# A change to a kernel

A Trainium2 kernel in raw Bass. Each change is traced through the code before it is run; then its result is given, and at the end why.

## The reference

~~~python
import numpy as np
import jax
import jax.numpy as jnp
def _softmax(x, axis=-1):
    return jax.nn.softmax(x, axis=axis)
def _gelu(x):
    return jax.nn.gelu(x, approximate=True)
def _silu(x):
    return jax.nn.silu(x)
def _sigmoid(x):
    return jax.nn.sigmoid(x)
def _layernorm(x, axis=-1, eps=1e-05):
    m = jnp.mean(x, axis=axis, keepdims=True)
    v = jnp.var(x, axis=axis, keepdims=True)
    return (x - m) / jnp.sqrt(v + eps)
def _scatter_add(tgt, idx, src, axis=0):
    return tgt.at[idx].add(src)
def _segment_sum(src, seg, n):
    return jax.ops.segment_sum(src, seg, n)
kernel_name = 'mk_cond_resid_d2_seqx_r2_b3b03e'
def setup_inputs(seed: int=0):
    np.random.seed(seed)
    _w = jnp.asarray
    def _rec_inputs():
        import jax
        import jax.numpy as jnp
        _rk = jax.random.key(seed)
        x = 7.22e-05 + 1 * jax.random.normal(jax.random.fold_in(_rk, 1), (8, 512, 512), jnp.float32)
        _lenS = 512 - jax.random.randint(jax.random.fold_in(_rk, 7), (8,), 0, max(1, 512 // 4) + 1, jnp.int32)
        _lenS2 = 512 - jax.random.randint(jax.random.fold_in(_rk, 8), (8,), 0, max(1, 512 // 4) + 1, jnp.int32)
        fside_BxSxS_0 = 4.13588e-05 + 0.999923 * jax.random.normal(jax.random.fold_in(_rk, 11), (8, 512, 512), jnp.float32)
        itok_B_18_1004 = jax.random.randint(jax.random.fold_in(_rk, 12), (8,), 18, 1005, jnp.int32)
        itok_B_0_7 = jax.random.randint(jax.random.fold_in(_rk, 13), (8,), 0, 8, jnp.int32)
        return (x, fside_BxSxS_0, itok_B_18_1004, itok_B_0_7)
    x, fside_BxSxS_0, itok_B_18_1004, itok_B_0_7 = _rec_inputs()
    def _L0_cond_setup():
        import jax, jax.numpy as jnp
        import numpy as np
        B, L1, L2, DIN, DOUT, H = (8, 512, 512, 512, 512, 16)
        DH = DOUT // H
        SCALE = 1.0 / np.sqrt(DH).astype(np.float32)
        key = jax.random.key(seed)
        ks = jax.random.split(key, 13)
        s = 0.02
        return {'seq1': jax.random.normal(ks[0], (B, L1, DIN), jnp.float32), 'seq2': jax.random.normal(ks[1], (B, L2, DIN), jnp.float32), 'seq_len1': jax.random.randint(ks[2], (B,), 1, L1 + 1, jnp.int32), 'Wq': jax.random.normal(ks[3], (DIN, DOUT), jnp.float32) * s, 'bq': jnp.zeros((DOUT,), jnp.float32), 'Wk': jax.random.normal(ks[4], (DIN, DOUT), jnp.float32) * s, 'bk': jnp.zeros((DOUT,), jnp.float32), 'Wv': jax.random.normal(ks[5], (DIN, DOUT), jnp.float32) * s, 'bv': jnp.zeros((DOUT,), jnp.float32), 'Wo': jax.random.normal(ks[6], (DOUT, DOUT), jnp.float32) * s, 'bo': jnp.zeros((DOUT,), jnp.float32), 'b_prev': jax.random.normal(ks[7], (1, 1, DIN), jnp.float32) * s, 'b_self': jax.random.normal(ks[8], (1, 1, DIN), jnp.float32) * s}
    _L0_cond_all = _L0_cond_setup()
    _L0_cond_in = {k: v for k, v in _L0_cond_all.items() if k in ('Wq', 'bq', 'Wk', 'bk', 'Wv', 'bv', 'Wo', 'bo', 'b_prev', 'b_self')}
    del _L0_cond_all
    def _L1_cond_setup():
        import jax, jax.numpy as jnp
        import numpy as np
        IN, HID, OUT, PART, E = (512, 2048, 512, 128, 8)
        B, N = (16, 1024)
        key = jax.random.key(seed)
        ks = jax.random.split(key, 8)
        s1 = 1.0 / np.sqrt(IN)
        s2 = 1.0 / np.sqrt(HID)
        return {'x': jax.random.normal(ks[0], (B, N, IN), dtype=jnp.float32), 'indices': jax.random.randint(ks[1], (B,), 0, E, dtype=jnp.int64), 'W1': jax.random.uniform(ks[2], (IN, HID), jnp.float32, -s1, s1), 'b1': jax.random.uniform(ks[3], (HID,), jnp.float32, -s1, s1), 'W2': jax.random.uniform(ks[4], (HID, OUT - PART), jnp.float32, -s2, s2), 'b2': jax.random.uniform(ks[5], (OUT - PART,), jnp.float32, -s2, s2), 'We': jax.random.uniform(ks[6], (E, HID, PART), jnp.float32, -s2, s2), 'be': jax.random.uniform(ks[7], (E, PART), jnp.float32, -s2, s2)}
    _L1_cond_all = _L1_cond_setup()
    _L1_cond_in = {k: v for k, v in _L1_cond_all.items() if k in ('W1', 'b1', 'W2', 'b2', 'We', 'be')}
    del _L1_cond_all
    return {'x': x, 'fside_BxSxS_0': fside_BxSxS_0, 'itok_B_18_1004': itok_B_18_1004, 'itok_B_0_7': itok_B_0_7, 'L0_cond_Wq': _L0_cond_in['Wq'], 'L0_cond_bq': _L0_cond_in['bq'], 'L0_cond_Wk': _L0_cond_in['Wk'], 'L0_cond_bk': _L0_cond_in['bk'], 'L0_cond_Wv': _L0_cond_in['Wv'], 'L0_cond_bv': _L0_cond_in['bv'], 'L0_cond_Wo': _L0_cond_in['Wo'], 'L0_cond_bo': _L0_cond_in['bo'], 'L0_cond_b_prev': _L0_cond_in['b_prev'], 'L0_cond_b_self': _L0_cond_in['b_self'], 'L1_cond_W1': _L1_cond_in['W1'], 'L1_cond_b1': _L1_cond_in['b1'], 'L1_cond_W2': _L1_cond_in['W2'], 'L1_cond_b2': _L1_cond_in['b2'], 'L1_cond_We': _L1_cond_in['We'], 'L1_cond_be': _L1_cond_in['be']}
def reference(x, fside_BxSxS_0, itok_B_18_1004, itok_B_0_7, L0_cond_Wq, L0_cond_bq, L0_cond_Wk, L0_cond_bk, L0_cond_Wv, L0_cond_bv, L0_cond_Wo, L0_cond_bo, L0_cond_b_prev, L0_cond_b_self, L1_cond_W1, L1_cond_b1, L1_cond_W2, L1_cond_b2, L1_cond_We, L1_cond_be):
    import jax
    import jax.numpy as jnp
    def _L0_cond_ref(seq1, seq2, seq_len1, Wq, bq, Wk, bk, Wv, bv, Wo, bo, b_prev, b_self):
        import jax, jax.numpy as jnp
        import numpy as np
        B, L1, L2, DIN, DOUT, H = (8, 512, 512, 512, 512, 16)
        DH = DOUT // H
        SCALE = 1.0 / np.sqrt(DH).astype(np.float32)
        b, l1, _ = seq1.shape
        l2 = seq2.shape[1]
        query = seq2 + b_self
        key = jnp.concatenate([seq1 + b_prev, seq2 + b_self], 1)
        value = jnp.concatenate([seq1, seq2], 1)
        q = (query @ Wq + bq).reshape(b, l2, H, DH).transpose(0, 2, 1, 3)
        k = (key @ Wk + bk).reshape(b, l1 + l2, H, DH).transpose(0, 2, 1, 3)
        v = (value @ Wv + bv).reshape(b, l1 + l2, H, DH).transpose(0, 2, 1, 3)
        score_prev = jnp.einsum('bhqd,bhkd->bhqk', q, k[:, :, :l1]) * SCALE
        score_self = (q * k[:, :, l1:]).sum(-1, keepdims=True) * SCALE
        mask = jnp.arange(l1)[None, :] < seq_len1[:, None]
        score_prev = jnp.where(mask[:, None, None, :], score_prev, -jnp.inf)
        score = jnp.concatenate([score_prev, score_self], -1)
        weights = jax.nn.softmax(score, axis=-1)
        attn = jnp.einsum('bhqk,bhkd->bhqd', weights[..., :-1], v[:, :, :l1])
        attn = attn + weights[..., -1:] * v[:, :, l1:]
        attn = attn.transpose(0, 2, 1, 3).reshape(b, l2, H * DH)
        return attn @ Wo + bo
    def _L1_cond_ref(x, indices, W1, b1, W2, b2, We, be):
        import jax, jax.numpy as jnp
        import numpy as np
        IN, HID, OUT, PART, E = (512, 2048, 512, 128, 8)
        B, N = (16, 1024)
        h = jax.nn.gelu(jnp.einsum('bni,ih->bnh', x, W1) + b1, approximate=False)
        shared_x = jnp.einsum('bnh,ho->bno', h, W2) + b2
        We_sel = We[indices]
        be_sel = be[indices]
        expert_x = jnp.einsum('bnh,bhp->bnp', h, We_sel) + be_sel[:, None, :]
        return jnp.concatenate([shared_x, expert_x], axis=-1)
    x = x + _L0_cond_ref(x, fside_BxSxS_0, itok_B_18_1004, L0_cond_Wq, L0_cond_bq, L0_cond_Wk, L0_cond_bk, L0_cond_Wv, L0_cond_bv, L0_cond_Wo, L0_cond_bo, L0_cond_b_prev, L0_cond_b_self)
    x = x + _L1_cond_ref(x, itok_B_0_7, L1_cond_W1, L1_cond_b1, L1_cond_W2, L1_cond_b2, L1_cond_We, L1_cond_be)
    return x
_drawn_inputs = setup_inputs
def setup_inputs(seed=0):
    import zlib
    import numpy as np
    out = dict(_drawn_inputs(seed))
    spreads = {'L0_cond_bq': (0.0, 0.8),
     'L0_cond_bk': (0.0, 2.0),
     'L0_cond_bv': (0.0, 0.705),
     'L0_cond_bo': (0.0, 0.306)}
    factors = {'fside_BxSxS_0': 8.0,
     'L0_cond_Wq': 8.0,
     'L0_cond_Wk': 8.0,
     'L0_cond_Wv': 3.721,
     'L0_cond_b_prev': 8.0,
     'L0_cond_b_self': 8.0,
     'L1_cond_b1': 21.333,
     'L1_cond_b2': 18.722,
     'L1_cond_be': 36.132}
    for name, (base, spread) in spreads.items():
        noise = np.random.default_rng([zlib.crc32(name.encode()), seed]).standard_normal(out[name].shape)
        drawn = base * np.exp(spread * noise) if base else spread * noise
        out[name] = jnp.asarray(drawn.astype(out[name].dtype))
    for name, factor in factors.items():
        out[name] = (out[name] * factor).astype(out[name].dtype)
    return out
~~~

## The kernel

This version passes the check below. Parts that the changes do not touch are left out, as marked.

~~~python
import concourse.bass as bass
from concourse import mybir
from contextlib import ExitStack
F32 = mybir.dt.float32
F32R = mybir.dt.float32r
I32 = mybir.dt.int32
ALU = mybir.AluOpType
ACT = mybir.ActivationFunctionType
AX = mybir.AxisListType
MASKED = -(2.0 ** 100)
DMA = 16
def cond_resid_program(nc, x, seq2, prev_len, expert, Wq, bq, Wk, bk, Wv, bv, Wo, bo, b_prev, b_self,
                       W1, b1, W2, b2, We, be, out):
    B, S, D = x.shape
    P = 128
    C = D // P
    DH = 32
    HG = P // DH
    H = D // DH
    HID = W1.shape[1]
    KH = HID // P
    CS = W2.shape[1] // P
    SCALE = float(DH) ** -0.5
    TILES = HG * C
    PAIR = TILES // 2
    SUMS = HG * (C - 1)
    KM = 3 * DH + 1
    KS = KM + 2
    QUAD = 32
# ... lines 30 to 35 stand in the diff
        return keep.enter_context(nc.semaphore(name))
    def wait(eng, s, n):
        if not isinstance(n, int) or n > 0:
            eng.wait_ge(s, n)
    def f(ap):
        return ap.bitcast(F32)
    with keep:
        ps_score = [keep.enter_context(nc.psum_tensor(f"ps_score{i}", [P, 512], F32)) for i in range(2)]
        ps_max = [keep.enter_context(nc.psum_tensor(f"ps_max{i}", [P, 512], F32)) for i in range(3)]
        ps_num = keep.enter_context(nc.psum_tensor("ps_num", [P, 512], F32))
        ps_proj = [keep.enter_context(nc.psum_tensor(f"ps_proj{i}", [P, 512], F32)) for i in range(2)]
        def sb(name, shape, dt=F32):
            return keep.enter_context(nc.sbuf_tensor(name, shape, dt))
        ident = sb("ident", [P, P], F32R)
# ... lines 50 to 56 left out
        def sb1(name, shape, dt=F32):
            return one.enter_context(nc.sbuf_tensor(name, shape, dt))
        w_hi = sb1("w_hi", [P, 3, C, D], F32R)
        w_lo = sb1("w_lo", [P, 3, C, D], F32R)
        in_hi = sb1("in_hi", [P, 2, C, S], F32R)
        in_lo = sb1("in_lo", [P, 2, C, S], F32R)
        parts = sb1("parts", [P, 4, S], F32R)
        k_lo, k_hi, q_hi, q_lo = (parts[:, n, :] for n in range(4))
        stacks = sb1("stacks", [P, 2, HG, 2, S], F32R)
        k_st, q_st = stacks[:, :, :, 0], stacks[:, :, :, 1]
        p_f = sb1("p_f", [P, TILES, S])
        before = one.enter_context(ExitStack())
# ... lines 69 to 74 left out
        w_raw = before.enter_context(nc.sbuf_tensor("w_raw", [P, 3, C, D], F32))
        before.close()
        v_st = sb1("v_st", [P, C, S])
        p_sum = sb1("p_sum", [P, HG, S])
        v2 = sb1("v2", [P, 4, S])
        num = sb1("num", [P, 2, S])
        spread = sb1("spread", [P, 2, S])
        own_rows, over_den_rows = spread[:, 0], spread[:, 1]
        raw = sb1("raw", [P, 4, S])
        turned = sb1("turned", [P, 4, S])
# ... lines 85 to 96 stand in the diff
        own_s1 = sb1("own_s1", [P, P])
        den = sb1("den", [P, P])
        own_s = (own_s0, own_s1)
        one.close()
        two = ExitStack()
        def sb2(name, shape, dt=F32):
            return two.enter_context(nc.sbuf_tensor(name, shape, dt))
# ... lines 104 to 140 left out
        masked = [[sem(f"masked{r}_{n}") for n in range(HG // 2)] for r in range(2)]
# ... lines 142 to 146 left out
        zeros_made = sem("zeros_made")
        den_ones_made = sem("den_ones_made")
# ... lines 149 to 156 left out
        v2_made = sem("v2_made")
        qk_f_made = sem("qk_f_made")
        v_made = sem("v_made")
        stacked = [[sem(f"stacked{r}_{j}") for j in range(HG)] for r in range(2)]
        max_mm, max_made = sem("max_mm"), sem("max_made")
        own_mm, own_made = sem("own_mm"), sem("own_made")
# ... lines 163 to 171 stand in the diff
        av_mm = sem("av_mm")
        ov_made = sem("ov_made")
        sum_made, den_mm = sem("sum_made"), sem("den_mm")
        den_made, num_made = sem("den_made"), sem("num_made")
        rden_made = sem("rden_made")
        attn_made = sem("attn_made")
# ... lines 178 to 203 left out
        def after(b, g, k):
            return b + (g + k) // C, (g + k) % C
# ... lines 206 to 217 left out
        def tiles_of_max(i):
            ends = (2, 4, 5, 7, 8, 10, 11, 13, 14, 15, TILES)
# ... lines 220 to 255 left out
        def first_max(t):
            return range(TILES * t // (3 * C), TILES * (t + 1) // (3 * C))
        def blocks(t, b, c, q):
            return t[bass.ds(b, 1)].rearrange("o (tb ti) f -> (o ti) tb f", ti=QUAD)[
# ... lines 260 to 265 left out
        m_s = ps_max[0][:, P:2 * P]
        ps_own = ps_max[1][:, 0:P]
        ps_den = ps_max[2][:, 0:P]
        ps_den_end = ps_score[0][:, 0:P]
        ps_hid = (ps_num, ps_max[2])
# ... lines 271 to 273 left out
        first_o = ps_proj + ps_max[0:2]
        ps_out = ps_score + ps_max[0:2]
        end_whole = (a_raw[:, 0], a_raw[:, 1], x_raw[:, :], x_t[:, :])
        @block.sync
        def _(sp):
# ... lines 279 to 289 left out
            def stack_pair(b, c, n):
                G, r = C * b + c, c % 2
                if n == 0:
                    wait(sp, q_lo_made, G + 1)
                    wait(sp, k_lo_made, G + 1)
                if c < 2:
                    wait(sp, score_mm, TILES * (G - 2) + place_of(C - 1, 2 * n + 1) + 1)
                    sp.dma_start(f(k_st[KM - 1:KM, r, 2 * n:2 * n + 2]), mask_dram[bass.ds(b, 1)]).then_inc(masked[r][n], DMA)
                for j in (2 * n, 2 * n + 1):
                    wait(sp, score_mm, TILES * (G - 2) + place_of(C - 1, j) + 1)
                    rows = slice(DH * j, DH * (j + 1))
                    for part, pair in enumerate((parts[rows, 1:3], parts[rows, 0:3:2], parts[rows, 1:4:2])):
                        sp.dma_start(f(stacks[DH * part:DH * (part + 1), r, j]), f(pair)).then_inc(stacked[r][j], DMA)
            def maxima(b, c, tiles):
                G, r = C * b + c, c % 2
                sp.wait_ge(m_lo_made, G + 1)
# ... lines 306 to 323 stand in the diff
                             num[:, c % 2]).then_inc(attn_stored[c % 2], DMA)
            def wide(n):
                if n < 4:
                    sp.wait_ge(turn_made, 2 * C * B)
                else:
# ... lines 329 to 333 left out
            def attended(b, c):
                wait(sp, a_lo_made, C * b + c - 1)
                wait(sp, sum_z_made, C * (b - 1))
                sp.dma_start(a_raw[:, c % 2], attn_dram[bass.ds(b, 1), c].rearrange("o p s -> (o p) s")).then_inc(a_landed[c % 2], DMA)
# ... lines 338 to 362 left out
            for n in range(HG // 2):
                stack_pair(0, 0, n)
            sp.wait_ge(ones_made[1], 1)
            for n in range(HG // 2):
                stack_pair(0, 1, n)
# ... lines 368 to 372 left out
            def batch(b, first, last):
                for g in range(C):
                    more = not (last and g >= 2)
# ... lines 376 to 384 left out
                    bound = not (last and g == C - 1)
                    if more:
                        stack_pair(*after(b, g, 2), 0)
                    if bound:
                        maxima(*after(b, g, 1), range(2))
                    if last and g == 3:
                        wide_late(EARLY)
                        wide_late(EARLY + 1)
                        wide_late(EARLY + 2)
                        attended(0, 3)
# ... lines 395 to 404 stand in the diff
                        for j in range(HG):
                            sp.wait_ge(stacked[1][j], stack_count(b, 3))
                        for r in range(2):
                            sp.wait_ge(attn_stored[r], 2 * DMA)
                        attended(0, 0)
# ... lines 410 to 412 left out
                    if bound:
                        own_weights(*after(b, g, 1))
                    if not (first and g < 2):
                        store(*after(b, g, -2))
            batches(sp, batch)
            def w2_piece(n):
                wait(sp, w2_lo_made, n - 1)
                sp.dma_start(w2_raw[:, n % 2], W2.rearrange("(k p) n -> p k n", p=P)[:, 2 * n:2 * n + 2]).then_inc(w2_landed[n % 2], DMA)
            def expert_weights(b, j):
                e = sp.value_load(ids[0:1, bass.ds(b, 1)], min_val=0, max_val=We.shape[0] - 1)
                src = We[bass.ds(e, 1)].rearrange("o (k p) n -> p (o k) n", p=P)[:, 4 * j:4 * j + 4]
                wait(sp, we_lo_made, 4 * b + j)
                sp.dma_start(we_raw[:, :, :], src).then_inc(we_landed, DMA)
            def expert_bias(b):
                e = sp.value_load(ids[0:1, bass.ds(b, 1)], min_val=0, max_val=be.shape[0] - 1)
                wait(sp, z_made, C * b)
                sp.dma_start(bias_2[:, CS:C], be[bass.ds(e, 1)].rearrange("o p -> p o"), allow_slow_non_contiguous=True).then_inc(be_landed, DMA)
            def keep_residual(b, c):
                sp.wait_ge(whole_made, C * b + c + 1)
                sp.dma_start(resid_dram[bass.ds(b, 1), c].rearrange("o p s -> (o p) s"), a_raw[:, c % 2]).then_inc(kept[c % 2], DMA)
            def fetch_residual(b, c):
# ... lines 434 to 436 left out
                sp.dma_start(a_raw[:, c % 2], resid_dram[bass.ds(b, 1), c].rearrange("o p s -> (o p) s")).then_inc(fetched[c % 2], DMA)
# ... lines 438 to 450 left out
            sp.wait_ge(av_mm, C * C * B)
            sp.wait_ge(sum_made, sums_of(C * B - 1, 1, HG - 1))
            expert_weights(0, 0)
            w2_piece(0)
            w2_piece(1)
# ... lines 456 to 463 stand in the diff
            for n in range(4, 6):
                w2_piece(n)
                wide_late(EARLY + n - 1)
            for r in range(2):
                sp.wait_ge(attn_stored[r], DMA * C * B // 2)
            attended(1, 0)
            attended(1, 1)
            w2_piece(6)
            wide_late(WIDE - 3)
            w2_piece(7)
            def rows(b, first, last):
# ... lines 475 to 511 left out
            batches(sp, rows)
# ... lines 513 to 515 left out
        def _(pool):
# ... lines 517 to 524 left out
            def own_value(b, c):
                G = C * b + c
                pool.wait_ge(ow_landed, HG * DMA * (G + 1))
                pool.wait_ge(v2_made, G + 1)
                pool.tensor_tensor(v2[:, c], v2[:, c], own_rows, ALU.mult).then_inc(ov_made, 1)
            def add_probabilities(b, g, n):
                G, (t, j) = C * b + g, added(n)
                i = place_of(t, j)
                pool.wait_ge(p_made, TILES * G + i + 1)
                if t == 1:
                    wait(pool, den_mm, G)
                    pool.tensor_tensor(p_sum[:, j], p_f[:, place_of(0, j)], p_f[:, i], ALU.add).then_inc(sum_made, 1)
                else:
                    pool.wait_ge(sum_made, sums_of(G, t - 1, j))
                    pool.tensor_tensor(p_sum[:, j], p_sum[:, j], p_f[:, i], ALU.add).then_inc(sum_made, 1)
# ... lines 540 to 542 left out
                pool.tensor_tensor(in_lo[:, at[0], at[1]], turned[:, j % 4], f(in_hi[:, at[0], at[1]]),
                                   ALU.subtract).then_inc(in_lo_made, 1)
            for j in range(2 * C):
                in_low(0, j)
            pool.wait_ge(w_lo_made, 3 * C)
            pool.wait_ge(bias_mm, 2)
# ... lines 549 to 555 stand in the diff
                        for n in range(SUMS // 2, SUMS):
                            add_probabilities(*after(b, g, -1), n)
                    if g == 1 and not last:
                        for j in range(C):
                            in_low(b + 1, j)
                    own_value(b, g)
# ... lines 562 to 573 left out
            def rows(b, first, last):
                for c in range(C if not last else 0):
                    add_residual(b, c)
            batches(pool, rows)
        @block.scalar
        def _(act):
            def weights_high(n):
                act.wait_ge(w_landed[n], DMA)
                for c in range(C):
                    act.copy(w_hi[:, n, c], w_raw[:, n, c]).then_inc(w_hi_made, 1)
            def in_high(b, j):
# ... lines 585 to 587 left out
                act.copy(in_hi[:, 1 - j // C, j % C], turned[:, j % 4]).then_inc(in_hi_made, 1)
# ... lines 589 to 596 left out
            def k_out(b, c):
                act.wait_ge(k_mm, C * b + c + 1)
                pb, pc = after(b, c, -1)
                for j in range(HG):
# ... lines 601 to 603 left out
            def v2_out(b, c):
                G = C * b + c
                act.wait_ge(v2_mm, G + 1)
                wait(act, num_made, G - 3)
                act.copy(v2[:, c], ps_proj[0][:, :]).then_inc(v2_made, 1)
            def v_out(b, t):
# ... lines 610 to 623 stand in the diff
                G, r = C * b + c, c % 2
                act.wait_ge(m_lo_made, G + 1)
                for t in tiles:
                    act.dma_start(f(q_st[KM:KM + 2, r, :, P * t:P * (t + 1)]),
                                  f(m_neg[DH * t:DH * t + 2 * HG, :])).then_inc(m_landed[r], DMA)
            def own_weight(b, c):
                G = C * b + c
# ... lines 631 to 636 stand in the diff
                wait(act, av_mm, C * (G - 1) + t + 1)
                wait(act, sum_made, sums_of(G - 1, max(t, 1), j))
                act.activation(p_f[:, i], ps_score[i % 2][:, :], ACT.Exp, scale=SCALE).then_inc(p_made, 1)
            def wide_high(n):
                if n < EARLY:
                    act.wait_ge(wide_landed[n % 4], DMA * (n // 4 + 1))
# ... lines 643 to 646 left out
                act.copy(wide_parts(n)[0], wide_buffer(n)).then_inc(wide_hi_made, 1)
# ... lines 648 to 658 left out
            act.wait_ge(bias_made, 1)
            k_out(0, 0)
            act.wait_ge(bias_made, 2)
            q_out(0, 0)
            weights_high(2)
            v2_out(0, 0)
# ... lines 665 to 671 stand in the diff
            v_out(0, 2)
            own_weight(0, 0)
            v_out(0, 3)
            def batch(b, first, last):
                for g in range(C):
                    nxt, nxt2 = after(b, g, 1), after(b, g, 2)
                    project = not (last and g >= 2)
# ... lines 679 to 691 stand in the diff
                            v_out(b, v_out_at[i])
                        if not last:
                            for j in in_hi_at.get((g, i), ()):
                                in_high(b + 1, j)
                        if i == k_at(g, first) and project:
                            k_out(*nxt2)
# ... lines 698 to 707 left out
            def w2_high(n):
                act.wait_ge(w2_landed[n % 2], DMA * (n // 2 + 1))
                if n == 0:
                    act.wait_ge(sum_made, sums_of(C * B - 1, 2, HG - 1))
                if n == 2:
                    act.wait_ge(den_mm, C * B)
                act.copy(w2_hi[:, 2 * n:2 * n + 2], w2_raw[:, n % 2]).then_inc(w2_hi_made, 1)
            def expert_high(b, j, first=False):
# ... lines 716 to 721 left out
                act.copy(we_hi[:, 4 * j:4 * j + 4], we_raw[:, :, :]).then_inc(we_hi_made, 1)
            def y_high(b, c, y=y_f):
# ... lines 724 to 726 left out
                act.copy(y_hi[:, c], y[:, :]).then_inc(y_hi_made, 1)
# ... lines 728 to 757 left out
            def rows(b, first, last):
# ... lines 759 to 785 left out
                        end_result(c, (2, 3))
            batches(act, rows)
        @block.vector
        def _(dve):
            dve.memset(sum_heads[:, :], 0.0).then_inc(zeros_made, 1)
            dve.memset(f(stacks[KM - 1:KS, 0]), 1.0).then_inc(ones_made[0], 1)
# ... lines 792 to 798 stand in the diff
            dve.tensor_copy(ident[:, :], ident_f[:, :]).then_inc(zeros_made, 1)
            dve.wait_ge(len_landed, DMA)
            dve.tensor_copy(len_f[:, :], len_i[:, :]).then_inc(zeros_made, 1)
            dve.tensor_copy(pos_f[:, :], pos_i[:, :]).then_inc(zeros_made, 1)
            dve.wait_ge(zeros_made, 1 + HG + 4)
            dve.tensor_scalar(mask[:, :], pos_f[:, :], len_f[:, 0:1], MASKED, ALU.is_ge, ALU.mult).then_inc(mask_made, 1)
# ... lines 805 to 820 left out
            def qk(b, c):
# ... lines 822 to 825 left out
                dve.scalar_tensor_tensor(out=qk_f[:, :], in0=ps_proj[1][:, :], scalar=bias[:, 2, c:c + 1],
                                         in1=q_f[:, :], op0=ALU.add, op1=ALU.mult).then_inc(qk_f_made, 1)
            def maximum(b, c, n):
                G = C * b + c
                dve.wait_ge(max_mm, TILES * G + n + 1)
                if n == 0:
# ... lines 832 to 837 stand in the diff
                dve.wait_ge(turn_mm, G + 1)
                dve.tensor_tensor(m_s, ps_max[0][:, 0:P], own_s[c % 2][:, :], ALU.max).then_inc(m_s_made, 1)
# ... lines 840 to 850 stand in the diff
                dve.tensor_tensor(own_s[c % 2][:, :], own_s[c % 2][:, :], m_s, ALU.subtract).then_inc(own_less_made, 1)
            def numerator(b, g):
                G = C * b + g
                dve.wait_ge(ov_made, G + 1)
                dve.wait_ge(av_mm, C * (G + 1))
                wait(dve, attn_stored[g % 2], DMA * (2 * b + g // 2))
                dve.tensor_tensor(num[:, g % 2], ps_num[:, :], v2[:, g], ALU.add).then_inc(num_made, 1)
            def denominator(b, g, ps=ps_den):
# ... lines 859 to 865 stand in the diff
                dve.wait_ge(den_made, G + 1)
                wait(dve, attn_made, G)
                dve.reciprocal(den[:, :], den[:, :]).then_inc(rden_made, 1)
            def wide_low(n):
                hi, lo = wide_parts(n)
# ... lines 871 to 887 left out
            def normalize(b, g):
                G, r = C * b + g, g % 2
                dve.wait_ge(over_den_landed, HG * DMA * (G + 1))
                dve.wait_ge(num_made, G + 1)
                dve.tensor_tensor(num[:, r], num[:, r], over_den_rows, ALU.mult).then_inc(attn_made, 1)
            def bias_sums(w):
                cols = ps_hid[w][:, 0:2 * C].rearrange("p (c s) -> p c s", s=2)
                for n, s in ((0, 1),) if w == 0 else ((1, 0), (2, 1)):
                    last = dve.tensor_tensor(bias[:, n, :], cols[:, :, s], b_qk[:, w, :], ALU.add)
# ... lines 897 to 911 left out
            weights_low(2, 2)
            for t in range(3 * C):
                for n in first_max(t):
                    maximum(0, 0, n)
                if t == 4:
# ... lines 917 to 922 stand in the diff
            own_less_max(0, 0)
            def batch(b, first, last):
                for g in range(C):
                    nxt, nxt2 = after(b, g, 1), after(b, g, 2)
                    project = not (last and g >= 2)
                    bound = not (last and g == C - 1)
                    started = not (first and g == 0)
                    for i in range(TILES):
# ... lines 931 to 936 stand in the diff
                        if i == k_at(g, first) + 1 and project:
                            k_low(*nxt2)
                        if i == q_at(g, first) + 1 and project:
                            q_low(*nxt2)
                        if i == 12 and started:
                            denominator(*after(b, g, -1))
                            if not (first and g < 2):
                                normalize(*after(b, g, -2))
                        if i == 12 and bound:
                            own_max(*nxt)
                            m_parts(*nxt)
                            own_less_max(*nxt)
                        if i == 13 and started:
                            one_over_den(*after(b, g, -1))
                            numerator(*after(b, g, -1))
# ... lines 952 to 1031 left out
            def rows(b, first, last):
# ... lines 1033 to 1073 left out
            batches(dve, rows)
        @block.tensor
        def _(pe):
            def three(ps, left, right, first, last):
                pe.matmul(ps, left[0], right[0], start=first, stop=False)
                pe.matmul(ps, left[0], right[1], start=False, stop=False)
                return pe.matmul(ps, left[1], right[0], start=False, stop=last)
            def bias_products(w):
# ... lines 1082 to 1084 left out
                for c in range(C):
                    at = 2 * c
                    for k in range(C):
                        mm = pe.matmul(ps_hid[w][:, at:at + 2], w_raw[:, w, k, P * c:P * (c + 1)], b_in[:, k, :],
                                       start=(k == 0), stop=(k == C - 1))
                mm.then_inc(bias_mm, 1)
# ... lines 1091 to 1095 left out
            def project(b, c, n, third):
                G = C * b + c
                ps = ps_proj[n % 2][:, :]
# ... lines 1099 to 1115 left out
                for k in range(C):
                    (l_hi, l_lo), (r_hi, r_lo) = weight(w, k, c), feature(s, k)
                    for left, right in ((l_hi, r_hi), (l_hi, r_lo), (l_lo, r_hi)):
                        if m // C == third:
                            mm = pe.matmul(ps, left, right, start=(m == 0), stop=(m == 3 * C - 1))
                        m += 1
                if third == 2:
                    mm.then_inc(done, 1)
            def values(b, t, third):
                ps = ps_proj[1 - t % 2][:, :]
# ... lines 1126 to 1134 left out
                for k in range(C):
                    l_hi, l_lo = in_hi[:, 1, k, keys], in_lo[:, 1, k, keys]
                    r_hi, r_lo = w_hi[:, 2, k], w_lo[:, 2, k]
                    for left, right in ((l_hi, r_hi), (l_hi, r_lo), (l_lo, r_hi)):
                        if m // C == third:
                            mm = pe.matmul(ps, left, right, start=(m == 0), stop=(m == 3 * C - 1))
                        m += 1
                if third == 2:
                    mm.then_inc(v_mm, 1)
            def max_tile(b, c, n):
# ... lines 1145 to 1148 left out
                wait(pe, max_made, TILES * G + n - 2)
# ... lines 1150 to 1156 left out
                pe.matmul(ps_max[n % 3][:, :], q_st[0:KM, r, j, P * t:P * (t + 1)], k_st[0:KM, r, j, :],
                          start=True, stop=True).then_inc(max_mm, 1)
            def own_scores(b, c):
                G = C * b + c
                pe.wait_ge(qk_f_made, G + 1)
                pe.wait_ge(max_made, TILES * (G + 1) - 2)
                for t in range(C):
                    mm = pe.matmul(ps_own[DH * t:DH * (t + 1), :], sum_heads[:, :], qk_f[:, P * t:P * (t + 1)],
# ... lines 1165 to 1173 stand in the diff
                T, r, (t, j) = TILES * (C * b + g) + i, g % 2, tile_at(i)
                if i == 0:
                    pe.wait_ge(m_landed[r], C * DMA * (2 * b + g // 2 + 1))
                wait(pe, p_made, T - 1)
                pe.matmul(ps_score[i % 2][:, :], k_st[0:KS, r, j, P * t:P * (t + 1)], q_st[0:KS, r, j, :],
                          start=True, stop=True).then_inc(score_mm, 1)
            def value_run(b, g):
# ... lines 1181 to 1184 left out
                for t in range(C):
                    for j in range(HG):
                        i, at = place_of(t, j), slice(DH * j, DH * (j + 1))
                        pe.wait_ge(p_made, TILES * G + i + 1)
                        mm = pe.matmul(ps_num[at, :], v_st[:, t, P * g + DH * j:P * g + DH * (j + 1)], p_f[:, i],
                                       start=(t == 0), stop=(t == C - 1))
                    mm.then_inc(av_mm, 1)
            def denominators(b, g, bound, ps=ps_den):
                G = C * b + g
                pe.wait_ge(sum_made, SUMS * (G + 1))
                if bound:
# ... lines 1196 to 1204 stand in the diff
            bias_products(1)
            for n, splits in zip(order, (1, 2, 2, 3)):
                if n == 0:
                    bias_products(0)
                pe.wait_ge(w_lo_made, C * splits)
                for third in range(3):
# ... lines 1211 to 1219 left out
            pe.wait_ge(den_ones_made, 2)
            def out_project(b, c, out=ps_proj):
# ... lines 1222 to 1224 left out
                for k in range(C):
                    mm = three(out[c % len(out)][:, :], (wo_hi[:, k, at], wo_lo[:, k, at]), (a_hi[:, k], a_lo[:, k]),
                               k == 0, k == C - 1)
                mm.then_inc(o_mm, 1)
# ... lines 1229 to 1236 left out
            def batch(b, first, last):
                for g in range(C):
                    nxt, nxt2 = after(b, g, 1), after(b, g, 2)
                    more = not (last and g >= 2)
                    bound = not (last and g == C - 1)
                    for i in range(TILES):
                        score_tile(b, g, i)
                        if bound:
                            for n in tiles_of_max(i):
                                max_tile(*nxt, n)
# ... lines 1247 to 1249 left out
                        for n in thirds_of(g, i, first) if more else ():
                            project(*nxt2, order[n // 3], n % 3)
                        if i == 11 and not (first and g == 0):
                            denominators(*after(b, g, -1), bound)
                        if i == 11 and bound:
                            own_scores(*nxt)
                            turn_max(*nxt)
# ... lines 1257 to 1260 left out
            def hidden(b, m, ks, first):
# ... lines 1262 to 1272 left out
                for k in ks:
                    if m < 2:
                        pe.wait_ge(y_lo_made, C * b + k + 1)
                    mm = three(ps_hid[m % 2][:, :], (w1_hi[:, k, at], w1_lo[:, k, at]), (y_hi[:, k], y_lo[:, k]),
                               k == 0, k == C - 1)
                if ks[-1] == C - 1:
                    mm.then_inc(h_mm, 1)
            def outputs(b, m, first):
# ... lines 1281 to 1285 left out
                for c in range(C):
# ... lines 1287 to 1292 left out
                    mm = three(ps_out[c][:, :], left, (h_hi[:, m % 2], h_lo[:, m % 2]), m == 0, m == KH - 1)
                mm.then_inc(out_mm, 1)
            def end_outputs():
                for m, c in ((KH - 2, 0), (KH - 2, 1), (KH - 1, 0), (KH - 1, 1),
# ... lines 1297 to 1301 left out
                    mm = three(ps_out[c][:, :], left, (h_hi[:, m % 2], h_lo[:, m % 2]), False, m == KH - 1)
                    if m == KH - 1:
                        mm.then_inc(end_mm, 1)
            def rows(b, first, last):
# ... lines 1306 to 1325 left out
            batches(pe, rows)
# ... lines 1327 to 1329 left out
def kernel(**inputs):
# ... lines 1331 to 1336 left out
    for name in _INS:
        a = _np.ascontiguousarray(inputs[name])
        arrays[f"in_{name}_dram"] = a
        args.append(nc.dram_tensor(f"in_{name}_dram", a.shape, _mybir.dt.from_np(a.dtype), kind="ExternalInput").ap())
    out = nc.dram_tensor("out_dram", inputs["x"].shape, _mybir.dt.float32, kind="ExternalOutput").ap()
# ... lines 1342 to 1344 left out
~~~

## The check

Each version is built for the chip and then run in the instruction-level simulator with its race detector on. The run must end, and the outputs must be finite and agree with the reference within bounds. A version can fail by a data race, a semaphore race, a deadlock, NaN or inf, wrong values, a read of memory that it has not written, or a refusal by the build. The simulator fills memory that was never written with NaN and refuses most reads of bytes that still belong to an earlier tile.

## Change 1, to the kernel above

~~~diff
--- before.py
+++ after.py
@@ -30,6 +30,8 @@
     assert (S, D, C, HG, H, KH, CS) == (512, 512, 4, 4, 16, 16, 3) and We.shape[2] == P
     attn_dram = nc.dram_tensor("attn_scratch", (B, C, P, S), F32, kind="Internal").ap()
     resid_dram = nc.dram_tensor("resid_scratch", (B, C, P, S), F32, kind="Internal").ap()
+    own_dram = nc.dram_tensor("own_scratch", (2, C, DH, P), F32, kind="Internal").ap()
+    den_dram = nc.dram_tensor("den_scratch", (C, DH, P), F32, kind="Internal").ap()
     mask_dram = nc.dram_tensor("mask_scratch", (B, 2, S), F32, kind="Internal").ap()
     keep = ExitStack()
     def sem(name):
@@ -85,12 +87,11 @@
         q_f = sb1("q_f", [P, S])
         qk_f = sb1("qk_f", [P, S])
         own_s0 = sb1("own_s0", [P, P])
-        m_hi = sb1("m_hi", [P, P], F32R)
         m_neg = sb1("m_neg", [P, P], F32R)
         less_hi = sb1("less_hi", [P, 1])
-        m_col = sb1("m_col", [P, C, 2 * HG])
+        m_col = sb1("m_col", [P, C, DH])
         sum_heads = sb1("sum_heads", [P, DH])
-        ones = sb1("ones", [P, DH])
+        ones = sb1("ones", [P, DH + HG - 1])
         bias = sb1("bias", [P, 3, C])
         b_in = sb1("b_in", [P, C, 2])
         b_qk = sb1("b_qk", [P, 2, C])
@@ -163,9 +164,10 @@
         turn_mm = sem("turn_mm")
         m_s_made, m_hi_made, m_lo_made = sem("m_s_made"), sem("m_hi_made"), sem("m_lo_made")
         m_landed = [sem(f"m_landed{r}") for r in range(2)]
-        m_twice = sem("m_twice")
+        m_rows = sem("m_rows")
         own_less_made, ow_made = sem("own_less_made"), sem("ow_made")
-        ow_landed = sem("ow_landed")
+        ow_stored, ow_landed = sem("ow_stored"), sem("ow_landed")
+        den_stored = sem("den_stored")
         over_den_landed = sem("over_den_landed")
         score_mm = sem("score_mm")
         p_made = sem("p_made")
@@ -306,18 +308,21 @@
                 for t in tiles:
                     sp.dma_start(f(q_st[KM:KM + 2, r, :, P * t:P * (t + 1)]),
                                  f(m_neg[DH * t:DH * t + 2 * HG, :])).then_inc(m_landed[r], DMA)
-            def rows_of(tile, t):
-                return bass.AP(tile[:, :].tensor, DH * t * P, [[P, HG], [0, DH], [1, P]])
             def own_weights(b, c):
                 G = C * b + c
-                sp.wait_ge(ow_made, G + 1)
-                for t in range(C):
-                    sp.dma_start(own_rows[:, P * t:P * (t + 1)], rows_of(own_s[c % 2], t)).then_inc(ow_landed, DMA)
+                sp.wait_ge(ow_stored, DMA * (G + 1))
+                for j in range(HG):
+                    sp.dma_start(own_rows[DH * j:DH * (j + 1), :].rearrange("k (t q) -> k t q", t=C),
+                                 own_dram[c % 2, :, j].partition_broadcast(DH)).then_inc(ow_landed, DMA)
+            def store_over_den():
+                sp.wait_ge(rden_made, C * B)
+                sp.wait_ge(over_den_landed, HG * DMA * (C * B - 1))
+                sp.dma_start(den_dram.rearrange("t k q -> (t k) q"), den[:, :]).then_inc(den_stored, DMA)
             def over_den(b, c):
-                G = C * b + c
-                sp.wait_ge(rden_made, G + 1)
-                for t in range(C):
-                    sp.dma_start(over_den_rows[:, P * t:P * (t + 1)], rows_of(den, t)).then_inc(over_den_landed, DMA)
+                sp.wait_ge(den_stored, DMA * (C * b + c + 1))
+                for j in range(HG):
+                    sp.dma_start(over_den_rows[DH * j:DH * (j + 1), :].rearrange("k (t q) -> k t q", t=C),
+                                 den_dram[:, j].partition_broadcast(DH)).then_inc(over_den_landed, DMA)
             def store(b, c):
                 wait(sp, attn_made, C * b + c + 1)
                 sp.dma_start(attn_dram[bass.ds(b, 1), c].rearrange("o p s -> (o p) s"),
@@ -395,10 +400,10 @@
                         residual(0, 1)
                         residual(0, 2)
                         residual(0, 3)
+                    if more:
+                        stack_pair(*after(b, g, 2), 1)
                     if not (first and g == 0):
                         over_den(*after(b, g, -1))
-                    if more:
-                        stack_pair(*after(b, g, 2), 1)
                     if last and g == 2:
                         for n in range(9, EARLY):
                             wide(n)
@@ -456,8 +461,9 @@
             expert_bias(0)
             w2_piece(2)
             expert_weights(0, 1)
+            store_over_den()
+            w2_piece(3)
             over_den(B - 1, C - 1)
-            w2_piece(3)
             store(B - 1, C - 2)
             store(B - 1, C - 1)
             expert_weights(0, 2)
@@ -549,7 +555,7 @@
             pool.wait_ge(mask_landed, 2 * DMA)
             pool.memset(ones[:, :], 0.0).then_inc(den_ones_made, 1)
             pool.wait_ge(den_ones_made, 1)
-            pool.memset(ones[:, C - 1:C], 1.0).then_inc(den_ones_made, 1)
+            pool.memset(ones[:, HG - 1:DH + HG - 1:HG], 1.0).then_inc(den_ones_made, 1)
             def batch(b, first, last):
                 for g in range(C):
                     if not (first and g == 0):
@@ -610,14 +616,10 @@
                 act.wait_ge(v_mm, C * b + t + 1)
                 wait(act, av_mm, C * C * b)
                 act.copy(v_st[:, t], ps_proj[1 - t % 2][:, :]).then_inc(v_made, 1)
-            def maxima_twice(b, c):
-                G = C * b + c
-                act.wait_ge(max_made, TILES * (G + 1))
-                act.copy(m_col[:, :, HG:2 * HG], m_col[:, :, 0:HG]).then_inc(m_twice, 1)
             def own_row(b, c):
                 G = C * b + c
                 act.wait_ge(own_mm, G + 1)
-                wait(act, ow_landed, HG * DMA * (G - 1))
+                wait(act, ow_stored, DMA * (G - 1))
                 wait(act, den_made, G - 1)
                 act.copy(own_s[c % 2][:, :], ps_own).then_inc(own_made, 1)
             def maxima(b, c, tiles):
@@ -631,6 +633,14 @@
                 act.wait_ge(own_less_made, G + 1)
                 wait(act, ov_made, G)
                 act.activation(own_s[c % 2][:, :], own_s[c % 2][:, :], ACT.Exp, scale=SCALE).then_inc(ow_made, 1)
+                wait(act, ow_landed, HG * DMA * (G - 1))
+                act.wait_ge(ow_made, G + 1)
+                act.dma_start(own_dram[c % 2].rearrange("t k q -> (t k) q"), own_s[c % 2][:, :]).then_inc(ow_stored, DMA)
+            def store_over_den(b, c):
+                G = C * b + c
+                act.wait_ge(rden_made, G + 1)
+                wait(act, over_den_landed, HG * DMA * G)
+                act.dma_start(den_dram.rearrange("t k q -> (t k) q"), den[:, :]).then_inc(den_stored, DMA)
             def probabilities(b, g, i):
                 G, (t, j) = C * b + g, tile_at(i)
                 act.wait_ge(score_mm, TILES * G + i + 1)
@@ -665,7 +675,6 @@
             k_out(0, 1)
             q_out(0, 1)
             v2_out(0, 1)
-            maxima_twice(0, 0)
             own_row(0, 0)
             v_out(0, 0)
             v_out(0, 1)
@@ -679,13 +688,14 @@
                     maximum = not (last and g == C - 1)
                     for i in range(TILES):
                         if i == 12 and maximum:
-                            maxima_twice(*nxt)
                             own_row(*nxt)
                         if i == 15 and maximum:
                             own_weight(*nxt)
                         probabilities(b, g, i)
                         if i == 13 and maximum:
                             maxima(*nxt, range(2, C))
+                        if i == 15 and not (first and g == 0):
+                            store_over_den(*after(b, g, -1))
                         if i == 0 and maximum and not (first and g == 0):
                             v2_out(*nxt)
                         if g == 0 and not first and i in v_out_at:
@@ -792,7 +802,7 @@
             dve.wait_ge(zeros_made, 1)
             for j in range(HG):
                 rows = slice(DH * j, DH * (j + 1))
-                dve.memset(sum_heads[rows, j:2 * HG:HG], 1.0).then_inc(zeros_made, 1)
+                dve.memset(sum_heads[rows, j:DH:HG], 1.0).then_inc(zeros_made, 1)
             dve.wait_ge(consts_made, 3)
             dve.tensor_reduce(less_hi[:, :], ident_f[:, :].rearrange("p (t k) -> p t k", k=DH)[:, :, HG:2 * HG],
                               AX.XY, ALU.add, negate=True).then_inc(zeros_made, 1)
@@ -832,6 +842,11 @@
                     wait(dve, turn_mm, G)
                 dve.tensor_reduce(m_col[:, n % C, n // C:n // C + 1], ps_max[n % 3][:, :], AX.X,
                                   ALU.max).then_inc(max_made, 1)
+            def maxima_rows(b, c):
+                G = C * b + c
+                dve.wait_ge(max_made, TILES * (G + 1))
+                dve.tensor_copy(m_col[:, :, HG:DH].rearrange("p t (n j) -> p t n j", j=HG),
+                                m_col[:, :, 0:HG].unsqueeze(2).to_broadcast([P, C, DH // HG - 1, HG])).then_inc(m_rows, 1)
             def own_max(b, c):
                 G = C * b + c
                 dve.wait_ge(own_made, G + 1)
@@ -840,11 +855,11 @@
             def m_parts(b, c):
                 G = C * b + c
                 dve.wait_ge(m_s_made, G + 1)
-                dve.tensor_scalar(m_hi[:, :], m_s, -1.0, None, ALU.mult).then_inc(m_hi_made, 1)
                 pb, pc = after(b, c, -1)
                 wait(dve, m_landed[pc % 2], C * DMA * (2 * pb + pc // 2 + 1))
+                dve.tensor_scalar(m_neg[:, :], m_s, -1.0, None, ALU.mult).then_inc(m_hi_made, 1)
                 dve.wait_ge(m_hi_made, G + 1)
-                dve.scalar_tensor_tensor(out=m_neg[:, :], in0=f(m_hi[:, :]), scalar=less_hi[:, 0:1], in1=m_s,
+                dve.scalar_tensor_tensor(out=m_neg[:, :], in0=f(m_neg[:, :]), scalar=less_hi[:, 0:1], in1=m_s,
                                          op0=ALU.mult, op1=ALU.subtract).then_inc(m_lo_made, 1)
             def own_less_max(b, c):
                 dve.wait_ge(m_s_made, C * b + c + 1)
@@ -859,7 +874,7 @@
                 G = C * b + g
                 dve.wait_ge(ow_made, G + 1)
                 dve.wait_ge(den_mm, G + 1)
-                wait(dve, over_den_landed, HG * DMA * G)
+                wait(dve, den_stored, DMA * G)
                 dve.tensor_tensor(den[:, :], ps, own_s[g % 2][:, :], ALU.add).then_inc(den_made, 1)
             def one_over_den(b, g):
                 G = C * b + g
@@ -917,6 +932,7 @@
                     k_low(0, 1)
                 if t == 8:
                     q_low(0, 1)
+            maxima_rows(0, 0)
             qk(0, 1)
             own_max(0, 0)
             m_parts(0, 0)
@@ -931,6 +947,8 @@
                         if bound:
                             for n in tiles_of_max(i):
                                 maximum(*nxt, n)
+                        if i == 10 and bound:
+                            maxima_rows(*nxt)
                         if not last:
                             for j in turn_at.get((g, i), ()):
                                 turn(b + 1, j)
@@ -1165,9 +1183,9 @@
                                    start=True, stop=True)
                 mm.then_inc(own_mm, 1)
             def turn_max(b, c):
-                pe.wait_ge(m_twice, C * b + c + 1)
+                pe.wait_ge(m_rows, C * b + c + 1)
                 for t in range(C):
-                    mm = pe.matmul(ps_max[0][DH * t:DH * t + 2 * HG, 0:P], m_col[:, t, :], f(ident[:, :]),
+                    mm = pe.matmul(ps_max[0][DH * t:DH * (t + 1), 0:P], m_col[:, t, :], f(ident[:, :]),
                                    start=True, stop=True)
                 mm.then_inc(turn_mm, 1)
             def score_tile(b, g, i):
@@ -1196,9 +1214,9 @@
                     pe.wait_ge(max_made, TILES * (G + 3) - 1)
                 wait(pe, den_made, G)
                 for j in range(HG):
-                    one_at = ones[:, C - 1 - j:C - 1 - j + 2 * HG]
+                    one_at = ones[:, HG - 1 - j:HG - 1 - j + DH]
                     for t in range(C):
-                        mm = pe.matmul(ps[DH * t:DH * t + 2 * HG, :], one_at, p_sum[:, j, P * t:P * (t + 1)],
+                        mm = pe.matmul(ps[DH * t:DH * (t + 1), :], one_at, p_sum[:, j, P * t:P * (t + 1)],
                                        start=(j == 0), stop=(j == HG - 1))
                 mm.then_inc(den_mm, 1)
             order = (1, 0, 3, 2)
~~~

### Trace

1. Hunks in order.
   - Two internal DRAM scratches appear: `own_dram` (2,4,32,128) and `den_dram` (4,32,128).
   - `m_hi` goes, `m_col` becomes [P,4,32], `ones` becomes [P,35].
   - `m_twice` becomes `m_rows`; `ow_stored` and `den_stored` are new.
   - SP: `own_weights` and `over_den` read DRAM with broadcast; `store_over_den` is added for the tail; `over_den` moves behind `stack_pair(...,1)`; in the tail `w2_piece(3)` moves ahead of `over_den`.
   - Pool: strided `ones`.
   - Act: `maxima_twice` removed; `own_row` waits `ow_stored`; `own_weight` stores `own_s`; `store_over_den` at i == 15.
   - DVE: `sum_heads` stride, `maxima_rows`, in-place `m_neg`, `den_stored` wait.
   - PE: `turn_max` and `denominators` fill 32 rows per quadrant.

2. Space. `m_hi` frees 512 bytes a partition, `m_col` adds 384, `ones` adds 12: net −116, or −96 if padded to 32 bytes. The total does not grow. Buffers behind `m_hi` slide down by at most 512 bytes; the second phase's layout stands in left-out lines.

3. Row layout. `sum_heads[rows, j:DH:HG]` sets columns j, j+4, ..., j+28 for head j, so `ps_own` row 32t+k holds head k%4. `ones[:, 3:35:4]` sets columns 3, 7, ..., 31. For j = 0 the window 3:35 has ones at 0, 4, ..., 28; for j = 3 the window 0:32 has them at 3, 7, ..., 31. Row k again collects head k%4, and the window stays within 35 columns. `maxima_rows` copies columns 0:4 to 4:32, where 7 × 4 = 28. All three agree, so rows 0 to 3 of each 32-row block are heads 0 to 3, as `own_dram[c % 2, :, j]` and `den_dram[:, j]` require.

4. Matmuls with 32 output rows. Does `start=(j == 0)` for t = 1 clear t = 0's bits in the same bank? Outputs start at partitions 0, 32, 64, 96. The Trainium skill's PSUM page states that a first matmul clears bits over the bank times the quadrants it writes, so the four groups are independent. Every row of `ps_den` and of the turned maxima is now written.

5. `m_col` order. `ends` has eleven entries, so the 16 maxima are issued through i = 10, and `maxima_rows` at i == 10 follows them on DVE, waiting `max_made` ≥ 16(G+1). `turn_max` waits `m_rows`. The next tile's first reduce waits `turn_mm` ≥ G, so neither columns 0:4 nor 4:32 are overwritten under PE. For the first tile all 32 columns are written before the turn. The copy's source and destination elements are disjoint.

6. The removed act wait on `max_made`. Could `own_row` read `ps_max[1]` while DVE still reduces that bank? `own_scores` waits `max_made` ≥ 16(G+1)−2, which covers tile 13, the last with n%3 = 1. Tiles 14 and 15 use banks 2 and 0. `own_mm` therefore suffices. `turn_max` into bank 0 waits for tile 15 through `m_rows`.

7. `m_neg` in place. The wait on `m_landed` now precedes the first write, so the previous tile's DMA reads are over. The second instruction waits `m_hi_made` and reads each element at the address it writes. `less_hi` is −1 on rows 4 to 7 and 0 on rows 0 to 3: rows 0 to 3 give rounded −m, rows 4 to 7 give hi − m. This is the same arithmetic as with `m_hi`; only one input is in PSUM.

8. `own_s` to `own_dram`. Act waits `ow_made` ≥ G+1 before issuing the store, so the exponential has completed. Can the store of G+1 start while the store of G is in flight, mixing counts of `ow_stored`? Before it, act waits `ov_made` ≥ G+1; that needs Pool's `own_value` G, which needs `ow_landed` ≥ 64(G+1), whose loads waited `ow_stored` ≥ 16(G+1). One store is outstanding at a time. The DMA page's warning on two DMAs sharing one semaphore is met by this chain. It also orders reuse of `own_rows` and of each `own_dram` half. For G = 2, `own_row` waits `ow_stored` ≥ 16 and `den_made` ≥ 1, freeing `own_s[0]` from both readers.

9. `den`. Store G waits `rden_made` ≥ G+1 and `over_den_landed` ≥ 64G, so the load of G−1 has left `den_dram`. `denominator` G+1 waits `den_stored` ≥ 16(G+1) before overwriting `den`. `one_over_den` waits `attn_made` ≥ G, so `over_den_rows` is free before load G. Act stores G = 0 to CB−2 (first trip: g = 1 stores 0; last trip: g = 3 stores CB−2), and SP stores CB−1. SP's wait of 64(CB−1) orders it behind act's last store. No count is skipped or doubled.

10. New act block at i == 15. It waits on DVE's i == 13 `one_over_den(G-1)`. That needs `den_mm` (PE i = 11), `ow_made` of G−1 from an earlier trip, and `normalize(G-2)`, whose load SP issues at the end of the previous trip. Act's i = 12 `own_row` precedes it. No printed requirement points to act work after i = 15.

11. SP reorder. `stack_pair(...,1)` waits for G's score tile 15 at most, which needs `p_made` only through tile 13. `over_den` then waits `den_stored`, posted after act's tile 15. `own_weights(nxt)` waits on a store issued before that tile. Does `stack_pair` need `over_den`? Its waits are `score_mm` only for n = 1, so the circle does not close.

12. Tail. `w2_piece(3)` waits `w2_lo_made` ≥ 2 and now precedes the load that `normalize(CB-1)` needs. If DVE normalized before the second `w2` low part, a cycle would result. `w2_piece(2)`, already ahead, needs `w2_lo_made` ≥ 1; act's `w2_high(1)` has only its landing wait. DVE's tail order is left out, so this stays undecided.

13. DMA operands. The destination [32,4,128] steps partitions in dim 0 only; the source is DRAM with a zero-step leading dim. The SBUF page's rule on partitions is kept.

14. Weighing. Numbers, buffer reuse and semaphore counts close. The riskiest new access is the `den_dram` round trip, closed by `wait(act, over_den_landed, HG * DMA * G)` and `den_stored`. What remains is the unseen tail order and the shifted overlay. The forecast is a pass.

Verdict before the run: it passes the check (chance of passing: 82 in 100).

### Result

The version passed the check. It also gave the right result on a Trainium2 chip.

## Why change 1 passed

A near version produced NaN or inf:

~~~text
NonfiniteError: den has 1219 nonfinite elements, 7.440185546875%
~~~

From that version to this one (the hunks that bear on the fault; 4 others are left out):

~~~diff
--- before.py
+++ after.py
@@ -88,10 +88,9 @@
         qk_f = sb1("qk_f", [P, S])
         own_s0 = sb1("own_s0", [P, P])
-        m_hi = sb1("m_hi", [P, P], F32R)
         m_neg = sb1("m_neg", [P, P], F32R)
         less_hi = sb1("less_hi", [P, 1])
-        m_col = sb1("m_col", [P, C, 2 * HG])
+        m_col = sb1("m_col", [P, C, DH])
         sum_heads = sb1("sum_heads", [P, DH])
-        ones = sb1("ones", [P, DH])
+        ones = sb1("ones", [P, DH + HG - 1])
         bias = sb1("bias", [P, 3, C])
         b_in = sb1("b_in", [P, C, 2])
@@ -557,5 +556,5 @@
             pool.memset(ones[:, :], 0.0).then_inc(den_ones_made, 1)
             pool.wait_ge(den_ones_made, 1)
-            pool.memset(ones[:, C - 1:C], 1.0).then_inc(den_ones_made, 1)
+            pool.memset(ones[:, HG - 1:DH + HG - 1:HG], 1.0).then_inc(den_ones_made, 1)
             def batch(b, first, last):
                 for g in range(C):
@@ -804,5 +803,5 @@
             for j in range(HG):
                 rows = slice(DH * j, DH * (j + 1))
-                dve.memset(sum_heads[rows, j:2 * HG:HG], 1.0).then_inc(zeros_made, 1)
+                dve.memset(sum_heads[rows, j:DH:HG], 1.0).then_inc(zeros_made, 1)
             dve.wait_ge(consts_made, 3)
             dve.tensor_reduce(less_hi[:, :], ident_f[:, :].rearrange("p (t k) -> p t k", k=DH)[:, :, HG:2 * HG],
@@ -844,8 +843,9 @@
                 dve.tensor_reduce(m_col[:, n % C, n // C:n // C + 1], ps_max[n % 3][:, :], AX.X,
                                   ALU.max).then_inc(max_made, 1)
-            def maxima_twice(b, c):
+            def maxima_rows(b, c):
                 G = C * b + c
                 dve.wait_ge(max_made, TILES * (G + 1))
-                dve.tensor_copy(m_col[:, :, HG:2 * HG], m_col[:, :, 0:HG]).then_inc(m_twice, 1)
+                dve.tensor_copy(m_col[:, :, HG:DH].rearrange("p t (n j) -> p t n j", j=HG),
+                                m_col[:, :, 0:HG].unsqueeze(2).to_broadcast([P, C, DH // HG - 1, HG])).then_inc(m_rows, 1)
             def own_max(b, c):
                 G = C * b + c
@@ -1184,7 +1184,7 @@
                 mm.then_inc(own_mm, 1)
             def turn_max(b, c):
-                pe.wait_ge(m_twice, C * b + c + 1)
+                pe.wait_ge(m_rows, C * b + c + 1)
                 for t in range(C):
-                    mm = pe.matmul(ps_max[0][DH * t:DH * t + 2 * HG, 0:P], m_col[:, t, :], f(ident[:, :]),
+                    mm = pe.matmul(ps_max[0][DH * t:DH * (t + 1), 0:P], m_col[:, t, :], f(ident[:, :]),
                                    start=True, stop=True)
                 mm.then_inc(turn_mm, 1)
@@ -1215,7 +1215,7 @@
                 wait(pe, den_made, G)
                 for j in range(HG):
-                    one_at = ones[:, C - 1 - j:C - 1 - j + 2 * HG]
+                    one_at = ones[:, HG - 1 - j:HG - 1 - j + DH]
                     for t in range(C):
-                        mm = pe.matmul(ps[DH * t:DH * t + 2 * HG, :], one_at, p_sum[:, j, P * t:P * (t + 1)],
+                        mm = pe.matmul(ps[DH * t:DH * (t + 1), :], one_at, p_sum[:, j, P * t:P * (t + 1)],
                                        start=(j == 0), stop=(j == HG - 1))
                 mm.then_inc(den_mm, 1)
~~~

The riskiest place is the move from four-row reads to whole-tile stores. `rows_of` took only HG = 4 of each 32 rows of `den`. Now `den_dram.rearrange("t k q -> (t k) q")` takes all 128 rows of `den[:, :]`, so every row must be finite, although the loads of `den_dram[:, j]` read back only the first HG rows of each block.

The passing version makes them so. `ones[:, HG - 1 - j:HG - 1 - j + DH]` gives 32 output rows. `ps[DH * t:DH * (t + 1), :]` writes whole quadrants. The strided `sum_heads` and `maxima_rows` repeat the heads on the same rows, so every row is a copy of a real head's denominator.

The near version wrote `ps[DH * t:DH * t + 2 * HG, :]`: 8 of 32 rows. `dve.tensor_tensor(den[:, :], ps, ...)` still read all 128: with the single one in `ones`, rows 4 to 7 of each block got zeros, so `den` there was the own weight alone, likely 0 in places, and its reciprocal inf. The message counts 1219 nonfinite of 16384 elements of `den`, 7.44%. Whether the reciprocal or the store was flagged, the message does not say. The first kernel also computed these spare rows; there, likely, the four-row reads kept them out of every copy. That only written rows carry results comes from the code.

The trace in hindsight. Steps 3 and 4 decided it: rows repeat each head, and "Every row of `ps_den` and of the turned maxima is now written". Step 4 did not connect this with the new full-tile stores, and step 14 ranked the `den_dram` round trip first, so the near version's danger was closed without being named as the main one.

The pass settles the two points left open: the tail order in step 12, which rested on left-out DVE lines, and the shifted second-phase layout in step 2. Step 10's "No printed requirement" is likewise borne out: the run ended.

To carry over. When a copy of a few rows becomes a store of the whole tile, check that every row behind it, back to the matmul's output rows, is written with real values and not left from earlier use of the bank.
